# A change to a kernel

A Trainium2 kernel in raw Bass. Each change is traced through the code before it is run; then its result is given, and at the end why.

## The inputs

From the reference program:

~~~python
kernel_name = 'mk_cond_resid_d4_seqx_r4_53b054'
~~~

The reference program's inputs, by name, type and shape:

~~~text
x: float32 [8, 256, 1024]
condB_coeff: float32 [8]
condB_codebook: float32 [8]
itok_B_0_23: int32 [8]
itok_B_4_50: int32 [8]
mask_Bx4096x4096_ik1: int32 [8, 1024, 1024]
L0_cond_W: float32 [1024, 1024]
L0_cond_b: float32 [1024]
L1_cond_weight: float32 [1024, 1024]
L1_cond_scale_log: float32 [1024, 8, 1]
L1_cond_lora_A: float32 [64, 1024]
L1_cond_lora_B: float32 [1024, 64]
L2_cond_W: float32 [1024, 1024]
L2_cond_b: float32 [1024]
L2_cond_lora_As: float32 [32, 1024, 16]
L2_cond_lora_Bs: float32 [32, 16, 1024]
L3_cond_A: float32 [64, 1024, 16]
L3_cond_B: float32 [64, 16, 1024]
~~~

## The kernel

This version passes the check below. Parts that the changes do not touch are left out, as marked.

~~~python
import concourse.bass as bass
from concourse import mybir
from contextlib import ExitStack
F32 = mybir.dt.float32
F32R = mybir.dt.float32r
I32 = mybir.dt.int32
U32 = mybir.dt.uint32
ALU = mybir.AluOpType
ACT = mybir.ActivationFunctionType
AXX = mybir.AxisListType.X
class Order:
    def __init__(self, engine, sem):
        self.engine, self.sem, self.base, self.n = engine, sem, 0, 0
# ... lines 14 to 18 left out
    def rebase(self, base):
        self.base, self.n = base, 0
def cond_resid_chain(nc, x, coeff, codebook, tok2, tok3, mask, w0, b0, w1, scale_log, lora_a, lora_b,
                     w2, b2, a2, bb2, a3, bb3, out):
    NB, T, D = x.shape
    P = 128
    KT = D // P
    R = a2.shape[2]
    RL = lora_a.shape[0]
    NBR = NB * R
    TT = T // P
    HALF = D // 2
    HT = KT // 2
    NCB = codebook.shape[0]
    NTH = NCB - 1
    EXT = D + 2 * NBR
    G = KT
    MR = 4
    L1_SCALE, L2_SCALE = 0.5, 2.0
# ... lines 38 to 50 left out
    def at(name, shape, dt, offset):
        return nc.alloc_sbuf_tensor_at(name, shape, dt, offset=offset)
    KB = 1024
    reg_p = base
    reg_ce = reg_p + 64 * KB
    reg_z1 = reg_ce + 16 * KB
# ... lines 57 to 61 left out
    Ph = at("P_hi", [P, KT, D], F32R, reg_p)
    Pl = at("P_lo", [P, KT, D], F32R, reg_p + 32 * KB)
    Ceh = at("C_hi", [P, KT, 2, NB, R], F32R, reg_ce)
    Cel = at("C_lo", [P, KT, 2, NB, R], F32R, reg_ce + 8 * KB)
# ... lines 66 to 77 stand in the diff
    gah = at("ga_hi", [P, D], F32R, reg_p + 16 * KB)
# ... lines 79 to 84 stand in the diff
    Mh = at("m_hi", [P, MR, HALF], F32R, reg_z1 + 32 * KB)
    Ml = at("m_lo", [P, MR, HALF], F32R, reg_z1 + 40 * KB)
    xTh = at("x_t_hi", [P, KT, T], F32R, reg_z1 + 48 * KB)
    xTl = at("x_t_lo", [P, KT, T], F32R, reg_z1 + 56 * KB)
    x1h = at("x1_t_hi", [P, KT, T], F32R, reg_z1 + 64 * KB)
    x1l = at("x1_t_lo", [P, KT, T], F32R, reg_z1 + 72 * KB)
    ring_i = at("mask_ring", [P, MR, D], I32, reg_ring)
    ring_f = at("merged_ring", [P, MR, D], F32, reg_ring)
# ... lines 93 to 95 left out
    w0_out = at("w0_out", [P, D], F32, reg_ring + 8 * KB)
    w0n = at("w0_nat", [P, KT, P], F32, reg_ring + 12 * KB)
    raw = at("w1_raw", [P, 2, HT, P], F32, reg_z3)
    wn = at("w1_norm", [P, 2, HT, P], F32, reg_z3 + 4 * KB)
    term_a = at("term_a", [P, HALF], F32, lo + 28 * KB)
    term_d = at("term_d", [P, HALF], F32, lo + 30 * KB)
    W1h = at("w1_hi", [P, KT, P], F32R, reg_z3 + 8 * KB)
    W1l = at("w1_lo", [P, KT, P], F32R, reg_z3 + 12 * KB)
    acc = at("acc", [P, 2, HALF], F32, reg_z3 + 16 * KB)
# ... lines 105 to 120 left out
    ident = const("ident", [P, P])
# ... lines 122 to 134 left out
    rs = const("scale_recip", [P, KT, G])
    rs_now = const("scale_recip_now", [P, KT])
    yc = const("y_col", [P, 1])
    tok = const("tokens", [P, 2, NB], I32)
    batch_off = const("batch_offset", [P, NB], I32)
    row_no = const("row_number", [P, 1], I32)
    slot_off = const("slot_offset", [P, 2, NB])
    slot_own = const("slot_own", [P, 2])
    rows = const("table_rows", [P, 2], U32)
    with ExitStack() as ctx:
        def sem(name):
            return ctx.enter_context(nc.semaphore(name))
        bank = [ctx.enter_context(nc.psum_tensor(f"bank{i}", [P, 512], F32)) for i in range(3)]
        dps = [ctx.enter_context(nc.psum_tensor(f"delta{i}", [P, D], F32)) for i in range(2)]
        bank += [dps[0][:, 0:512], dps[0][:, 512:1024], dps[1][:, 0:512], dps[1][:, 512:1024]]
        bank += [ctx.enter_context(nc.psum_tensor("bank7", [P, 512], F32))]
        s = {n: sem(n) for n in """small_in late_in lora_b_in lora_a_in w1_in0 w1_in1 a2_in b2_in a3_in b3_in w0_in w0_out_stored g_stored y_stored
# ... lines 152 to 158 stand in the diff
        w0t_in = [sem(f"w0t_in{t}") for t in range(KT)]
        mask_in = [sem(f"mask_in{t}") for t in range(MR)]
        w1_in = [s["w1_in0"], s["w1_in1"]]
        out_stored = [s["out_st0"], s["out_st1"]]
# ... lines 163 to 168 stand in the diff
            def row(v):
                return v.rearrange("(o n) -> o n", o=1)
            sp.dma_start(cb[:, :], row(codebook).broadcast_to([P, NCB])).then_inc(s["small_in"], 16)
            sp.dma_start(sc[:, :, :], scale_log.rearrange("(t p) g o -> p t (g o)", p=P)).then_inc(s["small_in"], 16)
# ... lines 173 to 178 left out
            def raw_next(g, ahead, h):
                src = w1_cols[h, bass.ds(g + ahead, 1)].rearrange("g p t c -> (g p) t c")
# ... lines 181 to 185 left out
            sp.dma_start(w0n[:, :, :], w0_cols[0]).then_inc(s["w0_in"], 16)
            sp.wait_ge(s["tok_in"], 32)
            for b in range(NB):
                slot = sp.value_load(tok[0:1, 0, b:b + 1], min_val=0, max_val=a2.shape[0] - 1)
                sp.dma_start(a2n[:, :, b, :], a2_rows[bass.ds(slot, 1)].rearrange("s p t r -> (s p) t r")).then_inc(s["a2_in"], 16)
# ... lines 191 to 195 left out
            sp.dma_start(cf[:, :], row(coeff).broadcast_to([P, NB])).then_inc(s["late_in"], 16)
            sp.dma_start(b0c[:, :], b0.rearrange("(t p) -> p t", p=P), allow_slow_non_contiguous=True).then_inc(s["late_in"], 16)
            def group(g, load_w1, load_w0):
                if load_w1:
                    for h in range(2):
                        raw_next(g, 3, h)
                if load_w0:
                    src = w0_cols[bass.ds(g + 1, 1)].rearrange("k p t c -> (k p) t c")
                    sp.wait_ge(s["w0_tr"], 2 * g + 2)
                    sp.dma_start(w0n[:, :, :], src).then_inc(s["w0_in"], 16)
                sp.wait_ge(s["w0_evac"], 2 * (g + 1))
                sp.dma_start(w0t_dram[bass.ds(g, 1)].rearrange("k p n -> (k p) n"), w0_out[:, :]).then_inc(s["w0_out_stored"], 16)
            def load_x(b):
                sp.dma_start(xn[:, :, :], x_rows[b] if isinstance(b, int) else x_rows[bass.ds(b, 1)].rearrange("b p t n -> (b p) t n")).then_inc(s["x_in"], 16)
            def load_mask(b, k):
                src = mask_rows[b, k] if isinstance(b, int) else mask_rows[bass.ds(b, 1), k].rearrange("b p n -> (b p) n")
                sp.dma_start(ring_i[:, k % MR], src).then_inc(mask_in[k % MR], 16)
            def load_w0t(k):
                sp.wait_ge(s["p_used"], KT * (G - 1) + k + 1)
                sp.dma_start(w0t[:, k], w0t_dram[k]).then_inc(w0t_in[k], 16)
            group(0, True, True)
# ... lines 217 to 222 stand in the diff
                sp.dma_start(g_dram[:, part, 0], ga[:, :].bitcast(F32)).then_inc(s["g_stored"], 16)
                sp.dma_start(g_dram[:, part, 1], a3p[:, :].bitcast(F32)).then_inc(s["g_stored"], 16)
            sp.wait_ge(s["y_stored"], 16)
# ... lines 226 to 232 stand in the diff
            load_x(0)
            group(G - 2, False, True)
            sp.wait_ge(s["eff_set"], 2 * G)
            load_mask(0, 0)
            load_mask(0, 1)
            sp.wait_ge(s["w0_out_stored"], 16 * (G - 1))
# ... lines 239 to 241 left out
            group(G - 1, False, False)
            for k in range(before_last, G - 1):
                load_w0t(k)
            sp.wait_ge(s["w0_out_stored"], 16 * G)
# ... lines 246 to 248 left out
            def store(b, t):
                for h in range(2):
                    sp.wait_ge(s["out_added"], 4 * b + 2 * t + h + 1)
                    dst = out_rows[b, t, h] if isinstance(b, int) else out_rows[bass.ds(b, 1), t, h].rearrange("b p n -> (b p) n")
                    sp.dma_start(dst, staged[:, h]).then_inc(out_stored[h], 16)
# ... lines 254 to 283 left out
        def _(pool):
# ... lines 285 to 293 left out
            nc.gpsimd.affine_select(out=own[:, :, :], in_=own[:, :, :], compare_op=ALU.is_ge, fill=0.0, base=R - 1,
                                    pattern=[[R, NB], [0, R]], channel_multiplier=-1).then_inc(s["own_set"], 1)
            nc.gpsimd.iota(batch_off[:, :], pattern=[[-R, NB]], base=0, channel_multiplier=0).then_inc(s["numbers_set"], 1)
            nc.gpsimd.iota(row_no[:, :], pattern=[[0, 1]], base=0, channel_multiplier=1).then_inc(s["numbers_set"], 1)
            pool.wait_ge(s["rows_set"], 1)
            nc.gpsimd.indirect_dma_start(b3n[:, :], None, bb3.rearrange("s r n -> (s r) n"),
                                         bass.IndirectOffsetOnAxis(rows[:, 1:2], 0)).then_inc(s["b3_in"], 16)
            nc.gpsimd.indirect_dma_start(b2n[:, :], None, bb2.rearrange("s r n -> (s r) n"),
                                         bass.IndirectOffsetOnAxis(rows[:, 0:1], 0)).then_inc(s["b2_in"], 16)
            step = Order(pool, s["pool_step"])
            def w2_eye(t):
                pool.wait_ge(w2_in[t], 16)
                blk = w2n[:, t, t * P:(t + 1) * P]
                nc.gpsimd.tensor_tensor(blk, blk, ident[:, :], ALU.add).then_inc(s["w2_eye"], 1)
            def sums(q, h):
                n = 2 * q + h
                pl = pooled[:, h]
                for i, (count, part) in enumerate(((2, term_b[:, :]), (4, term_c[:, :]), (5, term_d[:, :]), (6, term_b[:, :]))):
                    pool.wait_ge(s["terms"], 6 * n + count)
                    if i:
                        step.wait()
# ... lines 315 to 331 stand in the diff
            for t in range(5, KT):
                w2_eye(t)
            sums(0, 1)
# ... lines 335 to 357 stand in the diff
                    pool.wait_ge(s["p_ready"], 3 * G)
                    pool.wait_ge(s["p_hi"], 3 * G)
                else:
                    pool.wait_ge(s["u_done"], b)
                for j in range(4):
                    src = (Ceh if j < 3 else Cel)[:, :, :, bass.ds(b, 1), :].rearrange("p k s b r -> p k s (b r)").bitcast(F32)
                    ins = nc.gpsimd.tensor_copy(Cb[:, :, j], src)
                    ins.then_inc(s["c_ready"], 1)
            batch(0, first=True)
            with pool.Fori(1, NB) as b:
                batch(b)
        @block.scalar
        def _(act):
            for i, v in enumerate((tok2, tok3)):
                act.dma_start(tok[:, i], v.rearrange("(o n) -> o n", o=1).broadcast_to([P, NB])).then_inc(s["tok_in"], 16)
            act.wait_ge(s["small_in"], 32)
            nc.scalar.activation(sc[:, :, :], sc[:, :, :], ACT.Exp).then_inc(s["scale_set"], 1)
            def scaled(q, h, first=False):
                if h == 0:
                    if not first:
                        act.wait_ge(s["scaled"], KT * q)
                        act.wait_ge(s["scale_set"], 1)
                    nc.scalar.copy(sc_now[:, :], sc[:, :, bass.ds(q, 1)].rearrange("p t g -> p (t g)")).then_inc(s["scale_now"], 1)
                    act.wait_ge(s["scale_now"], q + 1)
                act.wait_ge(s["pool_added"], 2 * q + h + 1)
                for t in range(HT):
                    blk = pooled[:, h, t * P:(t + 1) * P]
                    nc.scalar.activation(blk, blk, ACT.Copy, scale=sc_now[:, h * HT + t:h * HT + t + 1]).then_inc(s["scaled"], 1)
            def norm(q, h, first=False):
                if h == 0:
                    if not first:
                        act.wait_ge(s["normed"], KT * q)
                    else:
                        act.wait_ge(s["recip_set"], 1)
                    nc.scalar.copy(rs_now[:, :], rs[:, :, bass.ds(q, 1)].rearrange("p t g -> p (t g)")).then_inc(s["rs_now_set"], 1)
                    act.wait_ge(s["rs_now_set"], q + 1)
                act.wait_ge(s["raw_used"], 2 * q + h + 1)
# ... lines 395 to 409 stand in the diff
                        nc.scalar.copy(dst, bank[n][:, :]).then_inc(s["p_hi"], 1)
                    else:
                        act.wait_ge(s["p_used"], KT * (g + 1))
                        dst = Ceh[:, bass.ds(g, 1)].rearrange("p k s b r -> p (k s b r)")
                        nc.scalar.copy(dst, bank[n][:, 0:2 * NBR]).then_inc(s["p_hi"], 1)
            def w0_evac(g, h, first=False):
                act.wait_ge(s["w0_tr"], 2 * g + h + 1)
                if not first:
                    act.wait_ge(s["w0_out_stored"], 16 * g)
                nc.scalar.copy(w0_out[:, h * 512:(h + 1) * 512], bank[7][:, :]).then_inc(s["w0_evac"], 1)
            def w2_hi(t):
                for h in range(2):
                    i = 2 * t + h
                    act.wait_ge(s["w2_tr"], i + 1)
                    nc.scalar.copy(Wh[:, h * HT:(h + 1) * HT, t * P:(t + 1) * P], bank[W2RING[i % 3]][:, :]).then_inc(s["w2_hi"], 1)
            def b3_set(h):
                act.wait_ge(s["b3_tr"], h + 1)
                nc.scalar.copy(b3t[:, h * HT:(h + 1) * HT, :], bank[MISC][:, :]).then_inc(s["b3_set"], 1)
            def b2_set(h):
                act.wait_ge(s["b2_tr"], h + 1)
                nc.scalar.mul(b2t[:, h * HT:(h + 1) * HT, :], bank[MISC][:, :], L2_SCALE).then_inc(s["b2_set"], 1)
# ... lines 431 to 434 left out
            for h in range(2):
                norm(0, h, first=True)
# ... lines 437 to 440 left out
            b3_set(1)
            w2_hi(3)
            b2_set(0)
            w2_hi(4)
# ... lines 445 to 491 stand in the diff
                nc.scalar.activation(ring_f[:, k % MR], ring_i[:, k % MR], ACT.Identity,
                                     bias=now[:, 1:2], scale=now[:, 0:1]).then_inc(s["s_set"], 1)
            def m_hi(b, k, first):
                act.wait_ge(s["v_set"], KT * b + k + 1)
                for h in range(2):
# ... lines 497 to 499 left out
                    nc.scalar.copy(Mh[:, n % MR], ring_f[:, k % MR, h * HALF:(h + 1) * HALF]).then_inc(s["h_set"], 1)
            def x_hi(b, parts=range(4)):
                for i in parts:
                    act.wait_ge(s["t_done"], 4 * b + i + 1)
                    nc.scalar.copy(xTh[:, 2 * i:2 * i + 2, :], bank[6 + i % 2][:, :]).then_inc(s["xt_hi"], 1)
            def batch_now(b):
                nc.scalar.copy(now[:, :], now_tab[:, bass.ds(b, 1), :].rearrange("p b c -> p (b c)")).then_inc(s["now_set"], 1)
# ... lines 507 to 549 left out
        def _(dve):
            step = Order(dve, s["dve_step"])
# ... lines 552 to 592 left out
            def add_delta(q, h, par, first=False):
                n = 2 * q + h
                if not first:
                    dve.wait_ge(s["terms"], 6 * (n - 1))
                dve.wait_ge(w1_in[h], 16 * (q + 1))
                dve.wait_ge(s["delta_done"], n + 1)
                nc.vector.tensor_tensor(wn[:, h], raw[:, h], dps[par][:, h * 512:(h + 1) * 512], ALU.add).then_inc(s["raw_used"], 1)
# ... lines 600 to 602 left out
            def terms_a(q, h, first=False, reused=True):
                n = 2 * q + h
                dve.wait_ge(s["normed"], HT * (n + 1))
                if not first:
                    dve.wait_ge(s["terms"], 6 * n)
                if reused:
                    dve.wait_ge(s["w1_ready"], n - 1)
                step.did(term(h, 0, acc[:, h]))
                step.did(term(h, 1, term_a[:, :]))
                term(h, 3, pooled[:, h]).then_inc(s["terms"], 1)
                if not first:
                    dve.wait_ge(s["pool_step"], 4 * n)
                term(h, 4, term_b[:, :]).then_inc(s["terms"], 1)
            def terms_b(q, h):
                n = 2 * q + h
                step.wait()
                nc.vector.scalar_tensor_tensor(out=acc[:, h], in0=acc[:, h], scalar=cb[:, 0:1], in1=term_a[:, :],
                                               op0=ALU.add, op1=ALU.add).then_inc(s["terms"], 1)
                term(h, 5, term_c[:, :]).then_inc(s["terms"], 1)
                term(h, 6, term_d[:, :]).then_inc(s["terms"], 1)
                dve.wait_ge(s["pool_step"], 4 * n + 1)
                term(h, 2, term_b[:, :]).then_inc(s["terms"], 1)
            def terms(q, h):
                terms_a(q, h)
                terms_b(q, h)
            def effective(q, h, par):
                dve.wait_ge(s["scaled"], HT * (2 * q + h + 1))
                dve.wait_ge(s["eye_done"], q + 1)
# ... lines 631 to 640 stand in the diff
                        hi = Ph[:, bass.ds(g, 1), cols].rearrange("p k n -> p (k n)").bitcast(F32)
                        lo_ = Pl[:, bass.ds(g, 1), cols].rearrange("p k n -> p (k n)")
                        nc.vector.tensor_tensor(lo_, bank[n][:, :], hi, ALU.subtract).then_inc(s["p_ready"], 1)
                    else:
                        hi = Ceh[:, bass.ds(g, 1)].rearrange("p k s b r -> p (k s b r)").bitcast(F32)
                        lo_ = Cel[:, bass.ds(g, 1)].rearrange("p k s b r -> p (k s b r)")
                        nc.vector.tensor_tensor(lo_, bank[n][:, 0:2 * NBR], hi, ALU.subtract).then_inc(s["p_ready"], 1)
            def w2_lo(t):
                for h in range(2):
                    i = 2 * t + h
                    dve.wait_ge(s["w2_hi"], i + 1)
                    dst = slice(h * HT, (h + 1) * HT), slice(t * P, (t + 1) * P)
                    nc.vector.tensor_tensor(Wl[:, dst[0], dst[1]], bank[W2RING[i % 3]][:, :], Wh[:, dst[0], dst[1]].bitcast(F32),
                                            ALU.subtract).then_inc(s["w2_lo"], 1)
            for h in range(2):
                add_delta(0, h, 0, first=True)
            terms_a(0, 0, first=True, reused=False)
            w2_lo(0)
            terms_b(0, 0)
            w2_lo(1)
            terms_a(0, 1, reused=False)
            w2_lo(2)
            terms_b(0, 1)
            w2_lo(3)
            w2_lo(4)
            effective(0, 0, 0)
            w2_lo(5)
            w1_lo(0, 0)
            w2_lo(6)
            for h in range(2):
                add_delta(1, h, 1)
# ... lines 672 to 689 stand in the diff
                    effective(g + 1, 0, 1 - par)
                    w1_lo(g + 1, 0)
                if quant == 2:
                    add_delta(g + 2, 1, par)
                    terms(g + 2, 0)
                if quant:
                    effective(g + 1, 1, 1 - par)
# ... lines 697 to 719 stand in the diff
            group(G - 2, 0, 1)
            def merged(b, k, first):
                if first:
                    dve.wait_ge(w0t_in[k], 16)
                dve.wait_ge(s["s_set"], KT * b + k + 1)
                nc.vector.tensor_tensor(ring_f[:, k % MR], ring_f[:, k % MR], w0t[:, k], ALU.add).then_inc(s["v_set"], 1)
# ... lines 726 to 731 left out
            def x_lo(b, parts=range(4)):
                for i in parts:
# ... lines 734 to 738 left out
            dve.wait_ge(s["p_used"], KT * (G - 1) + 5)
# ... lines 740 to 783 left out
        def _(pe):
            mm = nc.tensor.matmul
            pe.wait_ge(s["ident_set"], 1)
            pe.wait_ge(s["lora_b_in"], 16)
            for h in range(2):
                for t in range(HT):
                    ins = nc.tensor.transpose(bank[5 + h][0:RL, t * P:(t + 1) * P], lbn[:, h * HT + t, :], ident[:, :])
                ins.then_inc(s["lbt_tr"], 1)
            def delta(q, par, first=False):
                for h in range(2):
                    if first:
                        pe.wait_ge(s["lbt_set"], h + 1)
                    else:
                        pe.wait_ge(s["eff_set"], 2 * (q - 2) + h + 1)
                    for t in range(HT):
                        k = h * HT + t
                        ins = mm(dps[par][:, k * P:(k + 1) * P], lbt[:, k * P:(k + 1) * P], la[:, bass.ds(q * P, P)],
                                 start=(t == 0), stop=True, skip_group_check=True)
                    ins.then_inc(s["delta_done"], 1)
            def eye(q, par):
                pe.wait_ge(s["raw_used"], 2 * (q + 1))
# ... lines 805 to 815 stand in the diff
            delta(0, 0, first=True)
            def w2_transpose(t):
                pe.wait_ge(s["w2_eye"], t + 1)
                for h in range(2):
                    i = 2 * t + h
                    if i >= 3:
                        pe.wait_ge(s["w2_lo"], i - 2)
                    for j in range(HT):
                        k = h * HT + j
                        ins = nc.tensor.transpose(bank[W2RING[i % 3]][:, j * P:(j + 1) * P], w2n[:, t, k * P:(k + 1) * P], ident[:, :])
                    ins.then_inc(s["w2_tr"], 1)
            def b3_transpose(h):
# ... lines 828 to 831 left out
                for t in range(HT):
                    k = h * HT + t
                    ins = nc.tensor.transpose(bank[MISC][:, t * P:(t + 1) * P], b3n[:, k * P:(k + 1) * P], ident[:, :])
                ins.then_inc(s["b3_tr"], 1)
            def b2_transpose(h):
# ... lines 837 to 841 left out
                for t in range(HT):
                    k = h * HT + t
                    ins = nc.tensor.transpose(bank[MISC][:, t * P:(t + 1) * P], b2n[:, k * P:(k + 1) * P], ident[:, :])
                ins.then_inc(s["b2_tr"], 1)
            def v_part(k):
                h, j = k // HT, k % HT
                for t in range(KT):
                    ins = mm(bank[VBANK[h]][:, j * P:(j + 1) * P], w2n[:, t, k * P:(k + 1) * P], b3t[:, t],
                             start=(t == 0 and j == 0), stop=(t == KT - 1), skip_group_check=True)
                if j == HT - 1:
                    ins.then_inc(s["v_done"], 1)
            w2_transpose(0)
            w2_transpose(1)
            eye(0, 0)
            b3_transpose(0)
            w2_transpose(2)
            b3_transpose(1)
            delta(1, 1, first=True)
            w2_transpose(3)
            b2_transpose(0)
# ... lines 862 to 876 stand in the diff
            pe.wait_ge(s["b2c_in"], 16)
            for k in range(KT):
# ... lines 879 to 884 stand in the diff
                for h in range(2):
                    if h == 1:
                        pe.wait_ge(s["a3_set"], 1)
                    for t in range(HT):
                        ins = nc.tensor.transpose(bank[MISC][:, t * P:(t + 1) * P], a3n[:, h * HT + t].rearrange("p b r -> p (b r)"), ident[:, :])
                    ins.then_inc(s["a3_tr"], 1)
                for h in range(2):
                    if h == 0:
                        pe.wait_ge(s["a3_set"], 2)
                        pe.wait_ge(s["b3b2_set"], 1)
                    else:
                        pe.wait_ge(s["gsum_set"], 1)
                    mm(bank[MISC][:, :], b3b2[:, :], a3t[:, h * 512:(h + 1) * 512], start=True, stop=True).then_inc(s["ga_done"], 1)
            def x_transpose(b, i):
# ... lines 899 to 902 left out
                for j in range(2):
                    for t in range(TT):
                        k = 2 * i + j
# ... lines 906 to 954 stand in the diff
                for k in range(KT):
                    for o in range(KT):
                        h = o // HT
# ... lines 958 to 966 left out
                        dst = bank[o // 2][:, (o % 2) * T:(o % 2 + 1) * T]
                        cols = slice((o % HT) * P, (o % HT + 1) * P)
                        mh, ml = Mh[:, n % MR, cols], Ml[:, n % MR, cols]
                        mm(dst, mh, xTh[:, k], start=(k == 0 and o % 2 == 0), stop=False, skip_group_check=True)
                        mm(dst, mh, xTl[:, k], start=False, stop=False, skip_group_check=True)
                        ins = mm(dst, ml, xTh[:, k], start=False, stop=(k == KT - 1), skip_group_check=True)
                        if o % HT == HT - 1:
                            ins.then_inc(s["m_used"], 1)
                        elif k == KT - 1 and o % 2 == 1:
                            ins.then_inc(s["l0_done"], 1)
            def main(b, t, h, ks, first=False):
                o = bank[4 + h][:, :]
                toks = slice(t * P, (t + 1) * P)
                cols = slice(h * HALF, (h + 1) * HALF)
# ... lines 981 to 988 left out
            def rank(b):
                pe.wait_ge(s["c_ready"], 4 * (b + 1))
                for k in range(KT):
                    ck = Cb[:, k].rearrange("p j s r -> p (j s r)")
                    mm(bank[6][:, 0:T], ck, x1h[:, k], start=(k == 0), stop=False)
                    ins = mm(bank[6][:, 0:T], ck, x1l[:, k], start=False, stop=(k == KT - 1))
# ... lines 995 to 1053 left out
~~~

## The check

Each version is built for the chip and then run in the instruction-level simulator with its race detector on. The run must end, and the outputs must be finite and agree with the reference within bounds. A version can fail by a data race, a semaphore race, a deadlock, NaN or inf, wrong values, a read of memory that it has not written, or a refusal by the build. The simulator fills memory that was never written with NaN and refuses most reads of bytes that still belong to an earlier tile. The race detector takes semaphore waits and drains, with what follows from them, as order. Queue order serves between TensorE's matmuls and transposes, except in the row-tile case below; on another engine it does not order a compute instruction's write after an earlier compute instruction's read, whatever the distance. It also counts as data races, when nothing orders them, two engines on one PSUM bank and 32-partition quadrant, reads included; two matmuls from different row tiles of one tiling mode into one bank and quadrant; and two Pool instructions in which different Q7 cores both read or both write the same 16 partitions, the cores being counted from each operand's start partition. A wait on an engine's compute instruction covers its earlier compute instructions. Most reads of SBUF or PSUM bytes last written under another tensor's name are refused, padding included.

## Change 1, to the kernel above

~~~diff
--- before.py
+++ after.py
@@ -66,12 +66,12 @@
     w2n = at("w2_nat", [P, KT, D], F32, reg_p)
     lo = reg_p + 32 * KB
     b3n = at("b3_nat", [P, D], F32, lo)
-    b3t = at("b3_t", [P, KT, NBR], F32, lo + 4 * KB)
-    b2n = at("b2_nat", [P, D], F32, lo + 8 * KB)
-    b2t = at("b2_t", [P, KT, NBR], F32, lo + 12 * KB)
+    b3t = at("b3_t", [P, KT, NBR], F32, lo + 12 * KB)
+    b2n = at("b2_nat", [P, D], F32, lo + 24 * KB)
+    b2t = at("b2_t", [P, KT, NBR], F32, lo + 8 * KB)
     a3n = at("a3_nat", [P, KT, NB, R], F32, lo + 16 * KB)
     a3t = at("a3_t", [P, D], F32, lo + 20 * KB)
-    a2n = at("a2_nat", [P, KT, NB, R], F32, lo + 24 * KB)
+    a2n = at("a2_nat", [P, KT, NB, R], F32, lo + 4 * KB)
     lbn = at("lb_nat", [P, KT, RL], F32, lo + 28 * KB)
     own = at("own_batch", [P, NB, R], F32, reg_z3 + 20 * KB)
     b3b2 = at("b3_b2_t", [P, NBR], F32, reg_z3 + 20 * KB + 512)
@@ -79,6 +79,8 @@
     gal = at("ga_lo", [P, D], F32R, reg_p + 20 * KB)
     a3h = at("a3_hi", [P, D], F32R, reg_p + 24 * KB)
     a3l = at("a3_lo", [P, D], F32R, reg_p + 28 * KB)
+    W1h_early = at("w1_hi_early", [P, KT, P], F32R, reg_ce + 4 * KB)
+    W1l_early = at("w1_lo_early", [P, KT, P], F32R, reg_ce + 12 * KB)
     Wh = at("w2_hi", [P, KT, EXT], F32R, reg_z1)
     Wl = at("w2_lo", [P, KT, EXT], F32R, reg_z1 + 40 * KB)
     w0t = at("w0_t", [P, KT, D], F32, reg_z1)
@@ -152,7 +154,7 @@
             ub_in b2row_in x_in g_in recip_set tok_in b2c_in numbers_set rows_set ident_set ident_zero own_a own_b own_set ub_zero
             lbt_tr lbt_set w2_tr w2_hi w2_lo b3_tr b3_set b2_tr b2_set v_done v_hi v_lo bb_done a3_tr a3_set ga_done w2_eye ab_hi ab_lo b3b2_set y_set gsum_set scale_set cb_set coef_set ga_hi ga_lo
             delta_done raw_used eye_done rs_now_set normed terms pool_added scaled acc_ready eff_set w1_hi_set w1_ready
-            p_used p_done p_hi p_ready w0_eye w0_tr w0_evac dve_step pool_step act_step
+            p_used p_done p_hi p_ready w0_tr w0_evac dve_step pool_step act_step
             s_set v_set h_set m_ready m_used l0_done x1_hi x1_ready t_done xt_hi xt_ready u_done u_hi u_ready c_ready
             out_done out_added out_st0 out_st1 lora_pad now_set scale_now""".split()}
         w2_in = [sem(f"w2_in{t}") for t in range(KT)]
@@ -163,6 +165,14 @@
         block = ctx.enter_context(nc.Block())
         W2RING = [0, 1, 2]
         VBANK = [7, 2]
+        def w1_split(q):
+            return (W1h_early, W1l_early) if q in (0, 2) else (W1h, W1l)
+        def w1_free(q, h):
+            if q < 2:
+                return 0
+            if q < 4:
+                return KT * (q - 2) + (h + 1) * HT
+            return KT * (q - 1) + (h + 1) * HT
         MISC = 7
         @block.sync
         def _(sp):
@@ -217,6 +227,7 @@
             sp.wait_ge(s["y_set"], 1)
             sp.dma_start(y_dram.rearrange("b (r o) -> (b r) o", o=1), yc[:, :]).then_inc(s["y_stored"], 16)
             group(1, True, True)
+            group(2, True, True)
             sp.wait_ge(s["ga_hi"], 2)
             sp.wait_ge(s["ga_lo"], 2)
             for part, (ga, a3p) in enumerate(((gah, a3h), (gal, a3l))):
@@ -226,7 +237,7 @@
             sp.wait_ge(s["ub_zero"], 1)
             for q in range(3):
                 sp.dma_start(now_tab[q * 32 + R:q * 32 + 2 * R, :, 2], y_dram.rearrange("b r -> r b"), allow_slow_non_contiguous=True).then_inc(s["ub_in"], 16)
-            with sp.Fori(2, G - 3) as g:
+            for g in range(3, G - 3):
                 group(g, True, True)
             group(G - 3, False, True)
             sp.wait_ge(s["terms"], 6 * 2 * G)
@@ -315,17 +326,11 @@
                     step.did(nc.gpsimd.tensor_tensor(pl, pl, part, ALU.add))
                 step.wait()
                 nc.gpsimd.tensor_tensor(pl, pl, acc[:, h], ALU.add).then_inc(s["pool_added"], 1)
-            def w0_diag(g):
-                pool.wait_ge(s["w0_in"], 16 * g + 16)
-                blk = w0n[:, bass.ds(g, 1), :].rearrange("p k c -> p (k c)")
-                nc.gpsimd.tensor_tensor(blk, blk, ident[:, :], ALU.add).then_inc(s["w0_eye"], 1)
             def group(g, quant):
                 if quant:
                     sums(g + 1, 1)
                 if quant == 2:
                     sums(g + 2, 0)
-                if quant:
-                    w0_diag(g + 1)
             for t in range(5):
                 w2_eye(t)
             sums(0, 0)
@@ -335,23 +340,15 @@
             pool.wait_ge(s["ab_hi"], 1)
             nc.gpsimd.tensor_tensor(Wl[:, :, D:D + NBR], a2n[:, :, :, :].rearrange("p t b r -> p t (b r)"), Wh[:, :, D:D + NBR].bitcast(F32),
                                     ALU.subtract).then_inc(s["ab_lo"], 1)
-            w0_diag(0)
             sums(1, 0)
             group(0, 2)
+            group(1, 2)
             pool.wait_ge(s["ga_hi"], 1)
             nc.gpsimd.tensor_tensor(a3l[:, :], a3t[:, :], a3h[:, :].bitcast(F32), ALU.subtract).then_inc(s["ga_lo"], 1)
             pool.wait_ge(s["ga_hi"], 2)
             nc.gpsimd.tensor_tensor(gal[:, :], b2n[:, :], gah[:, :].bitcast(F32), ALU.subtract).then_inc(s["ga_lo"], 1)
-            group(1, 2)
-            per = 2 * 2 * 4
-            pairs = (G - 2) // 2
-            start = step.n
-            with pool.Fori(1, pairs) as j:
-                step.rebase(start + j * per - per)
-                group(2 * j, 2)
-                group(2 * j + 1, 2)
-                assert step.n == per
-            step.rebase(start + (pairs - 1) * per)
+            for g in range(2, G - 2):
+                group(g, 2)
             group(G - 2, 1)
             def batch(b, first=False):
                 if first:
@@ -395,15 +392,16 @@
                 for t in range(HT):
                     blk = wn[:, h, t]
                     nc.scalar.activation(blk, blk, ACT.Copy, scale=rs_now[:, h * HT + t:h * HT + t + 1]).then_inc(s["normed"], 1)
-            def w1_hi(q, h, first=False):
+            def w1_hi(q, h):
                 act.wait_ge(s["eff_set"], 2 * q + h + 1)
-                if not first:
-                    act.wait_ge(s["p_used"], KT * (q - 1) + (h + 1) * HT)
-                nc.scalar.copy(W1h[:, h * HT:(h + 1) * HT, :], acc[:, h]).then_inc(s["w1_hi_set"], 1)
-            def p_hi(g, stored=False):
-                if stored:
+                if w1_free(q, h):
+                    act.wait_ge(s["p_used"], w1_free(q, h))
+                dst = w1_split(q)[0][:, h * HT:(h + 1) * HT, :]
+                nc.scalar.copy(dst, acc[:, h]).then_inc(s["w1_hi_set"], 1)
+            def p_hi(g, parts=range(3)):
+                if g == HT:
                     act.wait_ge(s["g_stored"], 64)
-                for n in range(3):
+                for n in parts:
                     if n < 2:
                         act.wait_ge(s["p_done"], 2 * g + n + 1)
                         dst = Ph[:, bass.ds(g, 1), n * 512:(n + 1) * 512].rearrange("p k n -> p (k n)")
@@ -445,47 +443,68 @@
             scaled(0, 0, first=True)
             b2_set(1)
             w2_hi(5)
-            w1_hi(0, 0, first=True)
+            w1_hi(0, 0)
             w2_hi(6)
             scaled(0, 1, first=True)
             w2_hi(7)
             norm(1, 0)
-            w1_hi(0, 1, first=True)
+            w1_hi(0, 1)
             norm(1, 1)
             act.wait_ge(s["a2_in"], 16 * NB)
             nc.scalar.copy(Wh[:, :, D:D + NBR], a2n[:, :, :, :]).then_inc(s["ab_hi"], 1)
-            for h in range(2):
+            def v_hi(h):
                 act.wait_ge(s["v_done"], h + 1)
                 nc.scalar.copy(Wh[:, h * HT:(h + 1) * HT, D + NBR:EXT], bank[VBANK[h]][:, :]).then_inc(s["v_hi"], 1)
-            def group(g, quant, first=False, stored=False, tables=False):
+            def a3_set(h):
+                act.wait_ge(s["a3_tr"], h + 1)
+                nc.scalar.copy(a3t[:, h * 512:(h + 1) * 512], bank[MISC][:, :]).then_inc(s["a3_set"], 1)
+            scaled(1, 0)
+            norm(2, 0)
+            w1_hi(1, 0)
+            norm(2, 1)
+            scaled(1, 1)
+            w1_hi(1, 1)
+            v_hi(0)
+            scaled(2, 0)
+            v_hi(1)
+            norm(3, 0)
+            w1_hi(2, 0)
+            p_hi(0, range(2))
+            w0_evac(0, 0, first=True)
+            p_hi(0, range(2, 3))
+            norm(3, 1)
+            w0_evac(0, 1, first=True)
+            scaled(2, 1)
+            w0_evac(1, 0)
+            w1_hi(2, 1)
+            w0_evac(1, 1)
+            p_hi(1)
+            a3_set(0)
+            def group(g, quant, tables=False):
                 if quant:
                     scaled(g + 1, 0)
-                w0_evac(g, 0, first)
+                if tables:
+                    a3_set(1)
+                    act.wait_ge(s["a3_set"], 2)
+                    nc.scalar.copy(a3h[:, :], a3t[:, :]).then_inc(s["ga_hi"], 1)
+                w0_evac(g, 0)
                 if quant == 2:
                     norm(g + 2, 0)
                 if quant:
                     w1_hi(g + 1, 0)
                 if quant == 2:
                     norm(g + 2, 1)
+                if tables:
+                    act.wait_ge(s["gsum_set"], 2)
+                    nc.scalar.copy(gah[:, :], b2n[:, :]).then_inc(s["ga_hi"], 1)
                 if quant:
                     scaled(g + 1, 1)
-                w0_evac(g, 1, first)
-                p_hi(g, stored)
-                if tables:
-                    for h in range(2):
-                        act.wait_ge(s["a3_tr"], h + 1)
-                        nc.scalar.copy(a3t[:, h * 512:(h + 1) * 512], bank[MISC][:, :]).then_inc(s["a3_set"], 1)
+                w0_evac(g, 1)
+                p_hi(g)
                 if quant:
                     w1_hi(g + 1, 1)
-            group(0, 2, first=True, tables=True)
-            act.wait_ge(s["a3_set"], 2)
-            nc.scalar.copy(a3h[:, :], a3t[:, :]).then_inc(s["ga_hi"], 1)
-            act.wait_ge(s["gsum_set"], 2)
-            nc.scalar.copy(gah[:, :], b2n[:, :]).then_inc(s["ga_hi"], 1)
-            group(1, 2)
-            with act.Fori(1, (G - 2) // 2) as j:
-                group(2 * j, 2, stored=True)
-                group(2 * j + 1, 2)
+            for g in range(2, G - 2):
+                group(g, 2, tables=(g == 2))
             group(G - 2, 1)
             def signs(b, k):
                 act.wait_ge(mask_in[k % MR], 16 * (2 * b + k // MR + 1))
@@ -631,10 +650,13 @@
                 nc.vector.tensor_tensor(acc[:, h], pooled[:, h], dps[par][:, h * 512:(h + 1) * 512], ALU.add).then_inc(s["eff_set"], 1)
             def w1_lo(q, h):
                 dve.wait_ge(s["w1_hi_set"], 2 * q + h + 1)
-                nc.vector.tensor_tensor(W1l[:, h * HT:(h + 1) * HT, :], acc[:, h], W1h[:, h * HT:(h + 1) * HT, :].bitcast(F32),
+                hi, lo_ = w1_split(q)
+                nc.vector.tensor_tensor(lo_[:, h * HT:(h + 1) * HT, :], acc[:, h], hi[:, h * HT:(h + 1) * HT, :].bitcast(F32),
                                         ALU.subtract).then_inc(s["w1_ready"], 1)
-            def p_lo(g):
-                for n in range(3):
+            def p_lo(g, parts=range(3)):
+                if g == HT:
+                    dve.wait_ge(s["ga_lo"], 2)
+                for n in parts:
                     dve.wait_ge(s["p_hi"], 3 * g + n + 1)
                     if n < 2:
                         cols = slice(n * 512, (n + 1) * 512)
@@ -672,18 +694,47 @@
             effective(0, 1, 0)
             w2_lo(7)
             w1_lo(0, 1)
-            terms_a(1, 0)
-            for h in range(2):
+            def v_lo(h):
                 dve.wait_ge(s["v_hi"], h + 1)
                 dst = Wl[:, h * HT:(h + 1) * HT, D + NBR:EXT]
                 nc.vector.tensor_tensor(dst, bank[VBANK[h]][:, :], Wh[:, h * HT:(h + 1) * HT, D + NBR:EXT].bitcast(F32), ALU.subtract).then_inc(s["v_lo"], 1)
+            terms(1, 0)
+            terms(1, 1)
+            add_delta(2, 0, 0)
+            effective(1, 0, 1)
+            w1_lo(1, 0)
+            add_delta(2, 1, 0)
+            terms(2, 0)
+            effective(1, 1, 1)
+            w1_lo(1, 1)
+            v_lo(0)
+            terms(2, 1)
+            v_lo(1)
+            add_delta(3, 0, 1)
+            effective(2, 0, 0)
+            w1_lo(2, 0)
+            add_delta(3, 1, 1)
+            p_lo(0, range(2))
             dve.wait_ge(s["bb_done"], 1)
             nc.vector.tensor_tensor(b3b2[:, :], bank[MISC][:, 0:NBR], own[:, :, :].rearrange("p b r -> p (b r)"), ALU.mult).then_inc(s["b3b2_set"], 1)
             nc.vector.tensor_copy(yc[:, :], bank[MISC][:, NBR:NBR + 1]).then_inc(s["y_set"], 1)
-            terms_b(1, 0)
-            def group(g, par, quant):
+            terms_a(3, 0)
+            p_lo(0, range(2, 3))
+            terms_b(3, 0)
+            effective(2, 1, 0)
+            w1_lo(2, 1)
+            p_lo(1)
+            def gsum(h):
+                dve.wait_ge(s["ga_done"], h + 1)
+                cols = slice(h * 512, (h + 1) * 512)
+                nc.vector.scalar_tensor_tensor(out=b2n[:, cols], in0=b2n[:, cols], scalar=L2_SCALE, in1=bank[MISC][:, :],
+                                               op0=ALU.mult, op1=ALU.add).then_inc(s["gsum_set"], 1)
+            def group(g, par, quant, tables=False):
                 if quant:
                     terms(g + 1, 1)
+                if tables:
+                    for h in range(2):
+                        gsum(h)
                 if quant == 2:
                     add_delta(g + 2, 0, par)
                 if quant:
@@ -697,23 +748,8 @@
                 p_lo(g)
                 if quant:
                     w1_lo(g + 1, 1)
-            group(0, 0, 2)
-            for h in range(2):
-                dve.wait_ge(s["ga_done"], h + 1)
-                cols = slice(h * 512, (h + 1) * 512)
-                nc.vector.scalar_tensor_tensor(out=b2n[:, cols], in0=b2n[:, cols], scalar=L2_SCALE, in1=bank[MISC][:, :],
-                                               op0=ALU.mult, op1=ALU.add).then_inc(s["gsum_set"], 1)
-            group(1, 1, 2)
-            dve.wait_ge(s["ga_lo"], 2)
-            per = 2 * 2 * 2
-            pairs = (G - 2) // 2
-            start = step.n
-            with dve.Fori(1, pairs) as j:
-                step.rebase(start + j * per - per)
-                group(2 * j, 0, 2)
-                group(2 * j + 1, 1, 2)
-                assert step.n == per, step.n
-            step.rebase(start + (pairs - 1) * per)
+            for g in range(2, G - 2):
+                group(g, g % 2, 2, tables=(g == 2))
             dve.wait_ge(s["late_in"], 32)
             nc.vector.tensor_scalar(now_tab[:, :, 0], cf[:, :], 2.0, None, ALU.mult).then_inc(s["coef_set"], 1)
             nc.vector.tensor_scalar(now_tab[:, :, 1], cf[:, :], -1.0, None, ALU.mult).then_inc(s["coef_set"], 1)
@@ -805,11 +841,13 @@
                 mm(dps[par][:, bass.ds(q * P, P)], ident[:, :], ident[:, :], start=False, stop=True, skip_group_check=True).then_inc(s["eye_done"], 1)
             def w0_transpose(g, h, first=False):
                 if h == 0:
-                    pe.wait_ge(s["w0_eye"], g + 1)
+                    pe.wait_ge(s["w0_in"], 16 * (g + 1))
                 if not (first and h == 0):
                     pe.wait_ge(s["w0_evac"], 2 * g + h)
                 for j in range(HT):
                     ins = nc.tensor.transpose(bank[7][:, j * P:(j + 1) * P], w0n[:, h * HT + j, :], ident[:, :])
+                if g // HT == h:
+                    ins = mm(bank[7][:, (g % HT) * P:(g % HT + 1) * P], ident[:, :], ident[:, :], start=False, stop=True, skip_group_check=True)
                 ins.then_inc(s["w0_tr"], 1)
             pe.wait_ge(s["lora_pad"], 2)
             pe.wait_ge(s["lora_a_in"], 16)
@@ -862,15 +900,32 @@
             w2_transpose(4)
             b2_transpose(1)
             w2_transpose(5)
-            pe.wait_ge(s["w2_eye"], KT)
+            w2_transpose(6)
+            w2_transpose(7)
+            eye(1, 1)
+            delta(2, 0)
+            COLS = [(0, 512), (512, 1024), (1024, EXT)]
+            def comp(n, t, hi, lo_):
+                c0, c1 = COLS[n]
+                o = bank[n][:, 0:c1 - c0]
+                mm(o, hi[:, t], Wh[:, t, c0:c1], start=(t == 0), stop=False)
+                mm(o, hi[:, t], Wl[:, t, c0:c1], start=False, stop=False)
+                ins = mm(o, lo_[:, t], Wh[:, t, c0:c1], start=False, stop=(t == KT - 1))
+                if n == 2:
+                    ins.then_inc(s["p_used"], 1)
+                elif t == KT - 1:
+                    ins.then_inc(s["p_done"], 1)
+            pe.wait_ge(s["w2_lo"], 2 * KT)
+            for n in range(2):
+                for t in range(KT):
+                    if n == 0 and t % HT == 0:
+                        pe.wait_ge(s["w1_ready"], t // HT + 1)
+                    comp(n, t, *w1_split(0))
             pe.wait_ge(s["b2_set"], 2)
-            v_part(0)
-            w2_transpose(6)
-            v_part(1)
-            w2_transpose(7)
-            for k in range(2, HT):
+            for k in range(HT):
                 v_part(k)
-            pe.wait_ge(s["w2_lo"], 15)
+            eye(2, 0)
+            delta(3, 1)
             for k in range(HT, KT):
                 v_part(k)
             pe.wait_ge(s["v_lo"], 1)
@@ -879,6 +934,10 @@
                 mm(bank[MISC][:, 0:NBR], b3t[:, k], b2t[:, k], start=(k == 0), stop=(k == KT - 1), skip_group_check=True)
                 ins = mm(bank[MISC][:, NBR:NBR + 1], b3t[:, k], b2c[:, k:k + 1], start=False, stop=(k == KT - 1), skip_group_check=True)
             ins.then_inc(s["bb_done"], 1)
+            pe.wait_ge(s["v_lo"], 2)
+            pe.wait_ge(s["ab_lo"], 1)
+            for t in range(KT):
+                comp(2, t, *w1_split(0))
             def tables():
                 pe.wait_ge(s["a3_in"], 16 * NB)
                 pe.wait_ge(s["w0_evac"], 2)
@@ -906,49 +965,43 @@
                         c0 = j * T + t * P
                         ins = nc.tensor.transpose(bank[6 + i % 2][:, c0:c0 + P], xn[:, t, k * P:(k + 1) * P], ident[:, :])
                 ins.then_inc(s["t_done"], 1)
-            COLS = [(0, 512), (512, 1024), (1024, EXT)]
-            def group(g, par, quant, first=False, second=False, last=False):
+            def group(g, par, quant, last=False):
                 if quant:
                     eye(g + 1, 1 - par)
                 if quant == 2:
                     delta(g + 2, par)
-                if first:
-                    pe.wait_ge(s["w2_lo"], 2 * KT)
                 for t in range(KT):
                     if t % HT == 0:
                         pe.wait_ge(s["w1_ready"], 2 * g + t // HT + 1)
                     if t in (2, 5):
-                        if first and t == 2:
-                            pe.wait_ge(s["b3b2_set"], 1)
-                            pe.wait_ge(s["y_set"], 1)
-                        if second and t == 2:
+                        if g == 2 and t == 2:
                             pe.wait_ge(s["gsum_set"], 2)
-                        w0_transpose(g, t // HT, first)
+                        w0_transpose(g, t // HT)
                     if last and t >= 6:
                         pe.wait_ge(s["eff_set"], 2 * G)
                         if t == 7:
                             pe.wait_ge(s["w0_evac"], 2 * G)
                         x_transpose(0, t - 6)
-                    for n, (c0, c1) in enumerate(COLS):
-                        if t == 0 and first and n == 2:
-                            pe.wait_ge(s["v_lo"], 2)
-                            pe.wait_ge(s["ab_lo"], 1)
-                        if t == 0 and not first:
+                    for n in range(3):
+                        if t == 0:
                             pe.wait_ge(s["p_ready"], 3 * (g - 1) + n + 1)
-                        o = bank[n][:, 0:c1 - c0]
-                        mm(o, W1h[:, t], Wh[:, t, c0:c1], start=(t == 0), stop=False)
-                        mm(o, W1h[:, t], Wl[:, t, c0:c1], start=False, stop=False)
-                        ins = mm(o, W1l[:, t], Wh[:, t, c0:c1], start=False, stop=(t == KT - 1))
-                        if n == 2:
-                            ins.then_inc(s["p_used"], 1)
-                        elif t == KT - 1:
-                            ins.then_inc(s["p_done"], 1)
-            group(0, 0, 2, first=True)
+                        comp(n, t, *w1_split(g))
+            pe.wait_ge(s["b3b2_set"], 1)
+            pe.wait_ge(s["y_set"], 1)
+            w0_transpose(0, 0, first=True)
+            for t in range(KT):
+                if t % HT == 0:
+                    pe.wait_ge(s["w1_ready"], 2 + t // HT + 1)
+                if t in (1, 3, 6):
+                    n = (t + 1) // 2
+                    w0_transpose(n // 2, n % 2)
+                for n in range(3):
+                    if t == 0:
+                        pe.wait_ge(s["p_ready"], n + 1)
+                    comp(n, t, *w1_split(1))
             tables()
-            group(1, 1, 2, second=True)
-            with pe.Fori(1, (G - 2) // 2) as j:
-                group(2 * j, 0, 2)
-                group(2 * j + 1, 1, 2)
+            for g in range(2, G - 2):
+                group(g, g % 2, 2)
             group(G - 2, 0, 1)
             group(G - 1, 1, 0, last=True)
             def layer0(b, first=False):
~~~

### Trace

1. Hunks in order.
 - Allocation: `b3t` to lo+12 KB, `b2n` to lo+24, `b2t` to lo+8, `a2n` to lo+4. New `W1h_early` at reg_ce+4 KB and `W1l_early` at reg_ce+12 KB.
 - Semaphores: `w0_eye` dropped. Helpers `w1_split` and `w1_free` added.
 - SP: `group(2, True, True)` moved ahead of the `g_dram` stores; the loop is unrolled from 3.
 - Pool: `w0_diag` removed; `group(1, 2)` now stands before the `ga_lo` pair; the loop is unrolled.
 - ACT: `w1_hi` uses the split buffers, `p_hi` takes parts, a prologue replaces groups 0 and 1, and the tables work moves into group 2.
 - DVE: `w1_lo` and `p_lo` take the split and parts; prologue; `gsum` goes inside group 2.
 - PE: identity added to bank 7 by matmul, `comp`, and a prologue with n = 0 and 1 before `v_part`.

2. Sizes. `b3t` is [P, KT, NBR], and half of it is filled from a 512-column bank, so NBR = 128 and each moved table takes 4 KB. The new map of lo is b3n 0, a2n 4, b2t 8, b3t 12, a3n 16, a3t 20, b2n 24, lbn/term_a/term_d 28. No two of these 4 KB slots newly overlap. `Pl` row g lies at lo + 4g KB, so row 0 covers b3n, row 1 a2n, row 2 b2t, row 3 b3t, row 6 b2n.

3. Early `Pl` writes: could p_lo(1) overwrite a2n while it is read? Readers are ACT's `ab_hi` copy and Pool's `ab_lo` subtraction. `pe.wait_ge(s["ab_lo"], 1)` stands before `comp(2, t, *w1_split(0))`, and p_lo(1) follows p_hi(1), which follows `p_done` 3 from later matmuls. Both readers are ordered ahead. For p_lo(0), b3n's transposes precede the matmuls whose completion is awaited.

4. Does p_hi(0) overwrite w2n row 0 while `v_part` reads it? PE now raises `p_done` for n = 0, 1 before `v_part`. ACT, however, runs v_hi(0) and v_hi(1) before `p_hi(0, range(2))`, and v_hi(1) has `act.wait_ge(s["v_done"], h + 1)` with value 2, after the last `v_part`. That line closes the suspicion.

5. Early W1 buffers. `W1h_early` covers Ceh rows 4 to 7 (1 KB each), `W1l_early` Cel rows 4 to 7. Tenants are q = 0 and 2. For q = 2, `w1_free` gives (h+1)*4, the uses of q = 0; for q = 3, 8 + (h+1)*4, the uses of q = 1; for q = 4, 24 + (h+1)*4, those of q = 3. In the prologue `p_used` rises only with n == 2, which for q = 0 is the last pass over each t. `p_hi(4)` part 2 waits `p_used` 40, past group 2's 24. Any earlier tenant of reg_ce in the omitted lines is not visible.

6. PSUM banks. `comp` on 0 and 1 follows `w2_lo` 16, so the W2RING readers are done. Bank 2 in `comp(2, ...)` follows `v_lo` 2. Bank 7 for w0_transpose(0, 0) follows `b3b2_set` and `y_set`. The identity matmul with start=False adds to columns whose bits an fp32 transpose set, which agrees with the Trainium skill's PSUM page. DVE's first `effective(1, 0, 1)` needs `eye_done` 2, and eye(1, 1) is issued early.

7. DVE prologue, counts for n = 2q + h.
 - terms(1,0) needs `w1_ready` 1, terms(1,1) 2, terms(2,0) 3, terms(2,1) 4, terms_a(3,0) 5: each producer is issued earlier.
 - add_delta(3,0) needs `terms` 30, add_delta(3,1) 36: terms(2,0) and terms(2,1) stand before them.

8. Pool's step count. `sums` runs four parts, each with `step.did(...)`, so sums n ends at `pool_step` 4(n+1); the removed `per = 2 * 2 * 4` agrees. Pool's new order is sums(0,0), (0,1), ab_lo, sums(1,0), then group 0: (1,1), (2,0); group 1: (2,1), (3,0). That is n = 0 to 6, leaving `pool_step` at 28. Next come `pool.wait_ge(s["ga_hi"], 1)`, one subtraction, `pool.wait_ge(s["ga_hi"], 2)` and another. Only then does group(2, 2) run sums(3,1), n = 7.

9. Who raises `ga_hi` to 2? ACT in group(2, 2, tables=True): scaled(3,0) needs `pool_added` 7, which sums(3,0) gives. Then a3_set(1) and the a3h copy raise it to 1. After w0_evac(2,0), norm(4,0), w1_hi(3,0) and norm(4,1) comes `act.wait_ge(s["gsum_set"], 2)`, then the gah copy raises it to 2. So `ga_hi` 2 needs `gsum_set` 2. In addition norm(4,0) needs `raw_used` 9, from add_delta(4,0).

10. Who raises `gsum_set`? DVE's group(2, 0, 2, tables=True) begins with `terms(g + 1, 1)`, that is terms(3,1), and only afterwards calls `gsum(h)`; add_delta(4,0) follows that. In terms(3,1), n = 7. terms_a waits `pool_step` 28, which is met. terms_b issues acc, term_c and term_d, then `dve.wait_ge(s["pool_step"], 4 * n + 1)`, which is 29.

11. Could 29 come from anywhere else? The printed Pool code makes `step.did` only in `sums`, and the first such step past 28 is part 0 of sums(3,1). That part's own wait, `terms` 6*7 + 2 = 44, is met by terms_a, but Pool has not reached it: it stands at `ga_hi` 2. The cycle is: DVE at `pool_step` 29 waits for Pool; Pool at `ga_hi` 2 waits for ACT; ACT cannot pass norm(4,0) (`raw_used` 9) nor `gsum_set` 2 without DVE. In the former order `gsum` came after DVE's group 0 and before terms(2,1), and Pool's sums(2,1) came after `ga_lo`, so there the chain was open. Moving `gsum` behind terms(3,1) while Pool keeps `ga_lo` ahead of sums(3,1) closes it.

12. Remaining places. The removed `w0_eye` wait becomes `w0_in` 16*(g+1), on the DMA itself. SP's group(2) waits `raw_used` 9, behind the same stuck DVE. PE waits `gsum_set` 1 in `tables()`, stalled likewise. Nothing there feeds the cycle from outside.

13. Forecast. The prologue's buffer and bank reuse closes on printed waits. The three-engine cycle at DVE's terms(3,1), Pool's `ga_hi` 2 and ACT's group 2 does not depend on timing, so the run should stop in group 2 with no instruction able to proceed.

Verdict before the run: it deadlocks (chance of passing: 3 in 100).

### Result

The version failed with a data race.

~~~text
PsumBankConflict: PSUM bank conflict (core 0): Activation READ(bank7) and the earlier PE WRITE(bank7) both use PSUM bank 7, partitions 0-31, and nothing orders them: the earlier instruction is PE instruction #366 and engine Activation is only synchronized with PE instructions through #347.
Prior Instruction I-2977 :  PE Matmult wait:S[w0_evac]>=2 out=[dt.float32@bank7_set:[[512, 128], [1, 128]]] in=[dt.float32@ident_101_set:[[128, 128], [1, 128]], dt.float32@a3_nat_58_set:[[1024, 128], [1, 128]]] start_tensor_calc=True stop_tensor_calc=True is_transpose=True tile_size=(128, 128) tile_position=(0, 0) 
Current Instruction I-1115 : ACT TensorCopy wait:S[w0_out_stored]>=16 out=[dt.float32@w0_out_84_set+512:[[1024, 128], [1, 512]]] in=[dt.float32@bank7_set:[[512, 128], [1, 512]]]  update:S[w0_evac]++1
~~~

## Trying a fix

The message sets PE #366, the `a3n` transpose in `tables()` waiting `w0_evac` 2, against ACT's bank 7 copy into `w0_out+512` with `w0_out_stored` 16, which is `w0_evac(1, 1)`. The new PE prologue runs `w0_transpose(1, 0)` and `(1, 1)` before `tables()`, but its count stayed 2; four evacuations must be awaited. Two further faults are mended. As steps 8 to 11 find, Pool must run `sums(3, 1)` before `ga_hi` 2; moving only `gsum` leaves ACT's `norm(4, 0)` in the cycle. In `w0_transpose`, each transpose starts with `start_tensor_calc=True`, as the message prints for its kind, so the Trainium skill's PSUM page leaves only the last block's bits set. The identity overwrites any other block. Rewriting the diagonal block by a starting matmul sets its bits.

~~~diff
--- before.py
+++ after.py
@@ -344,9 +344,10 @@
             group(0, 2)
             group(1, 2)
+            group(2, 2)
             pool.wait_ge(s["ga_hi"], 1)
             nc.gpsimd.tensor_tensor(a3l[:, :], a3t[:, :], a3h[:, :].bitcast(F32), ALU.subtract).then_inc(s["ga_lo"], 1)
             pool.wait_ge(s["ga_hi"], 2)
             nc.gpsimd.tensor_tensor(gal[:, :], b2n[:, :], gah[:, :].bitcast(F32), ALU.subtract).then_inc(s["ga_lo"], 1)
-            for g in range(2, G - 2):
+            for g in range(3, G - 2):
                 group(g, 2)
             group(G - 2, 1)
@@ -848,4 +849,5 @@
                     ins = nc.tensor.transpose(bank[7][:, j * P:(j + 1) * P], w0n[:, h * HT + j, :], ident[:, :])
                 if g // HT == h:
+                    mm(bank[7][:, (g % HT) * P:(g % HT + 1) * P], w0n[:, g, :], ident[:, :], start=True, stop=False, skip_group_check=True)
                     ins = mm(bank[7][:, (g % HT) * P:(g % HT + 1) * P], ident[:, :], ident[:, :], start=False, stop=True, skip_group_check=True)
                 ins.then_inc(s["w0_tr"], 1)
@@ -941,5 +943,5 @@
             def tables():
                 pe.wait_ge(s["a3_in"], 16 * NB)
-                pe.wait_ge(s["w0_evac"], 2)
+                pe.wait_ge(s["w0_evac"], 4)
                 for h in range(2):
                     if h == 1:
~~~

ACT runs `w0_evac(1, 1)` before `p_hi(1)` and `a3_set(0)`, so count 4 is reachable and orders bank 7. Pool's group 2 needs no `ga_lo`, and `p_lo(4)` still waits for it, so the cycle opens. The extra matmul writes the same transpose with its bits set before the identity is added. Remaining risk lies in left-out lines, above all earlier users of the moved tables and early buffers, and in a fault later than the first message. Chance of passing: 70 in 100.

The patched version passed the check.

The run confirms that the three edits together pass; none was run alone, and the patched version was not run on a chip. They cure the bank 7 race, and by recount the Pool cycle and the lost diagonal block. They give up an early `ga_lo` pair, now behind `sums(3, 1)` and `sums(4, 0)`, and transpose each diagonal block twice. No further place to mend shows in the printed lines.

## Why change 1 failed

The rule comes from the task's check: two engines on one PSUM bank and quadrant need an order, reads included. Formerly only group 0 stood before `tables()`, so 2 covered every earlier `w0_evac` read of bank 7. A chip could be harmed as well: by the Trainium skill's PSUM page, two engines on one bank and quadrant at the same time raise `PSUM_COLLISION`, and the colliding read mostly returns wrong data.

The trace in hindsight. No step checked the `w0_evac` wait in `tables()`. Step 6 followed bank 7 only as far as `w0_transpose(0, 0)`; counting the evacuations before the unchanged wait gives 4. Step 13 is therefore false where it says that the prologue's bank reuse closes on printed waits, and its stop in group 2 comes later in the program than this race.

Step 6 is also false about the identity: for `g % HT` other than 3, a later transpose in the same bank has cleared the block's bits, so the `start=False` matmul overwrites the block instead of adding to it. The removed `w0_diag` added the identity in SBUF, where no such bits matter.

The cycle in steps 9 to 11 recounts correctly (28, 29, 44, `raw_used` 9) but lies after the prologue, and no run showed it. The patched version lacks it, because Pool runs `group(2, 2)` before it waits on `ga_hi`.

To carry over. When a change moves more users of a PSUM bank ahead of an unchanged wait, recount the wait against every read of that bank now before it that no other wait covers; where a matmul adds to a transposed float32 block, check that no matmul or transpose with the start flag in the same bank and quadrants comes between the block's last write and the add.
